# A change to a kernel

A Trainium2 kernel in raw Bass. Each change is traced through the code before it is run; then its result is given, and at the end why.

## The inputs

The reference program's inputs, by name, type and shape:

~~~text
x: float32 [32, 64, 1024]
itok_B_0_15: int32 [32]
itok_B_0_2: int32 [32]
itok_B_3_7: int32 [32]
L0_cond_weights: float32 [16, 64, 64]
L1_cond_weights: float32 [16, 64, 64]
L2_cond_W: float32 [1024, 1024]
L2_cond_lora_A: float32 [5, 1024, 32]
L2_cond_lora_B_w: float32 [1024, 32]
L3_cond_weight: float32 [8, 1024, 1024]
~~~

## The kernel

This version passes the check below. Parts that the changes do not touch are left out, as marked.

~~~python
import contextlib
import numpy as np
import concourse.bass as bass
from concourse import mybir
F32 = mybir.dt.float32
F32R = mybir.dt.float32r
I32 = mybir.dt.int32
ALU = mybir.AluOpType
ACT = mybir.ActivationFunctionType
AX = mybir.AxisListType
P = 128
B, T, D = 32, 64, 1024
NC_, NL, R, NA = 16, 5, 32, 8
KT = D // P
PAIRS = B // 2
CH = 4
CT = B * T // CH
CB = B // CH
CP = PAIRS // CH
SLOTS = B // 2 + NA // 2
SURE = B // 2
RAW = 4
RING = 12
UNIT = 2 * D
HALF = KT // 2
WARM = 26
BATCH0, BATCH1, SINGLE = (0, 5), (5, 5), (10, 1)
LOAD_A, LOAD_B = (11, 1), (12, 1)
THIS = (13, 4)
PLACE_A, PLACE_B, NEXT_A = (17, 2), (19, 2), (21, 2)
NEXT_B = PLACE_A
MORE = (23, 1)
WORD = 24
N_SLOTS, N_ACTIVE, ADAPTER = 0, 1, 2
HEAD = 16
C_E, C_S, C_B = 0, NA, NA + SLOTS
C_SIZE = C_B + B
def constants():
    small = np.zeros((1, C_SIZE), np.float32)
    small[0, C_E:C_E + NA] = np.arange(NA)
    small[0, C_S:C_S + SLOTS] = np.arange(SLOTS)
    small[0, C_B:C_B + B] = np.arange(B)
    before = np.tril(np.ones((B, B), np.float32), -1).reshape(1, B * B)
    eye = np.concatenate([np.eye(P), np.concatenate([np.eye(T)] * 2)], axis=1).astype(np.float32)
    return small, before, eye
def build(nc, xt, indices, w0t, w1, wt, lora_a, lora_b, w3t, small_c, before_c, eye_c, out):
    at = [1152]
    def sb(name, shape, dtype, offset=None):
        size = 4 * int(np.prod(shape[1:]))
        if offset is None:
            offset = at[0]
            at[0] += (size + 31) // 32 * 32
        return nc.alloc_sbuf_tensor_at(name, shape, dtype, offset=offset)
# ... lines 54 to 58 left out
    stage = sb("stage", [P, 2, D], F32)
    st = sb("st", [P, 2, 2, P], F32R)
# ... lines 61 to 77 left out
    before = xT[0:1, 1, 2 * CT:4 * CT]
# ... lines 79 to 81 left out
    def unit(g, part):
        return ring[:, g * UNIT + part * D:g * UNIT + (part + 1) * D]
    ps = [nc.alloc_psum_tensor(f"ps{i}", [P, 2, 512], F32) for i in range(4)]
    ps_low = ps[2]
    l2_banks = [ps[i][:, j, :] for i in (0, 1, 3) for j in range(2)]
    NB = len(l2_banks)
    def ps_l2(c, o):
        return l2_banks[(KT * c + o) % NB]
    def acc(i):
        return ps[(1, 3)[i % 2]]
    mixed_ps = [ps[0], ps[2]]
    sem = {}
    def s(name):
        if name not in sem:
            sem[name] = nc.alloc_semaphore(name)
        return sem[name]
    def x3_split(slot, k, start, n):
        at_slot = 2 * P * (slot % 2) + start
        return aT[:, 0, k, at_slot:at_slot + n]
    def r_tile(h):
        return aT[:, 1, 2 * h:2 * h + 2, :].rearrange("p k n -> p (k n)")
    tab = aT[:, 1, HALF:KT, :].rearrange("p k (c n) -> p (k c) n", n=P)
    def in_two(ap):
        return ap.rearrange("p (q n) -> p q n", q=2)
    def adapter_raw(t):
        return in_two(raw[:, t % RAW, :])
    def adapter_loaded(t, n):
        return s(f"raw{t % RAW}"), n * 32 + 16 * (t // RAW + 2)
    def w_unit(u):
        return u // 2, u % 2
    def w_raw(u):
        return half_w(raw[:, u, :] if u < RAW else late(u))
    def wait_w(eng, u):
        eng.wait_ge(s(f"raw{u}") if u < RAW else s(f"w_raw{u}"), 16)
    def wait_x(eng, c, k):
        if c == 0:
            eng.wait_ge(s(f"x0_{k}"), 16)
        else:
            eng.wait_ge(s(f"x_in{c}"), 32)
    def low_parts_of(part):
        return ps_low[:, :, :].rearrange("p a (j t n) -> p (a j) t n", t=2, n=P)[:, :, part, :]
    def of_batch(ap, h):
        return ap.rearrange("p (j h n) -> p j h n", h=2, n=T)[:, :, h, :]
    def a_raw_of(b):
        return a_raw[:, b % CB, :], s(f"a_raw{b % CB}"), 16 * (b // CB + 1)
    def w_diagonals(u):
        q, h = w_unit(u)
        return [k for k in (2 * q, 2 * q + 1) if k // HALF == h]
    def w_dst(u, part):
        q, h = w_unit(u)
        v = ring[:, :].rearrange("p (g t n) -> p g t n", t=2, n=D)
        return v[:, HALF * h:HALF * (h + 1), part, 256 * q:256 * (q + 1)]
    def slot_word(eng, slot):
        return eng.value_load(plan[0:1, HEAD + slot:HEAD + slot + 1], min_val=0, max_val=2 ** WORD - 1)
    def get(word, field):
        return (word >> field[0]) & (2 ** field[1] - 1)
    def batches(word):
        return [get(word, BATCH0), get(word, BATCH1)]
    def ring_place(eng, word, field):
        return nc.s_assert_within(eng.snap(get(word, field) * (HALF * UNIT)), 0, (RING - HALF) * UNIT)
    def head(eng, i, lo, hi):
        return eng.value_load(plan[0:1, i:i + 1], min_val=lo, max_val=hi)
    BEFORE3 = 8 * CH
    with nc.Block() as block:
        @block.sync
        def _(sp):
            xv = xt.rearrange("(k p) n -> p k n", p=P)
            wv = wt.rearrange("(k p) o -> p k o", p=P)
            def load_w(u):
                q, h = w_unit(u)
                sp.dma_start(w_raw(u), wv[:, HALF * h:HALF * (h + 1), 256 * q:256 * (q + 1)])\
                  .then_inc(s(f"raw{u}") if u < RAW else s(f"w_raw{u}"), 16)
            def load_x0(k):
                sp.dma_start(xT[:, k, 0:CT], xv[:, k, 0:CT]).then_inc(s(f"x0_{k}"), 16)
            def load_x(c):
                for h in range(2):
                    ks = slice(HALF * h, HALF * (h + 1))
                    sp.dma_start(xT[:, ks, CT * c:CT * (c + 1)], xv[:, ks, CT * c:CT * (c + 1)]).then_inc(s(f"x_in{c}"), 16)
            def load_a(b):
                if b >= CB:
                    sp.wait_ge(s("a_lo"), b - CB + 1)
                dst, loaded, _ = a_raw_of(b)
                l = sp.value_load(toks[0:1, 1, b:b + 1], min_val=0, max_val=NL - 1)
                sp.dma_start(dst, lora_a[bass.ds(l, 1), :, :].rearrange("a p n -> p (a n)")).then_inc(loaded, 16)
            sp.dma_start(w1_s, w1).then_inc(s("w1"), 16)
            sp.dma_start(w0_s, w0t).then_inc(s("w0"), 16)
# ... lines 168 to 176 left out
            for b in range(CB):
                load_a(b)
            sp.wait_ge(s("w_lo"), 1)
            sp.dma_start(b_raw, lora_b).then_inc(s("b_raw"), 16)
            for u in range(RAW, KT):
# ... lines 182 to 185 left out
            for b in range(CB, 3 * CB):
                load_a(b)
            sp.wait_ge(s("w_lo"), KT)
            sp.wait_ge(s("plan"), 1)
            load_x(2)
# ... lines 191 to 193 left out
            def load_adapter(n, t0):
                e = sp.value_load(plan[0:1, bass.ds(n + ADAPTER, 1)], min_val=0, max_val=NA - 1)
                for t in range(t0, t0 + HALF):
                    sp.wait_ge(s("w_lo"), n * KT + (t + KT - RAW + 1))
                    src = w3t[bass.ds(e, 1), t * P:(t + 1) * P, :].rearrange("a p (q n) -> p (a q) n", q=2)
                    sp.dma_start(adapter_raw(t), src).then_inc(s(f"raw{t % RAW}"), 16)
            def first_adapters(k, t0):
                e = head(sp, ADAPTER + k, 0, NA - 1)
                for t in range(t0, t0 + HALF):
                    sp.wait_ge(s("w_lo"), KT * k + t + KT - RAW + 1)
                    src = w3t[bass.ds(e, 1), t * P:(t + 1) * P, :].rearrange("a p (q n) -> p (a q) n", q=2)
                    sp.dma_start(adapter_raw(t), src).then_inc(s(f"raw{t % RAW}"), 16)
            def store(i, word):
                rows, single = batches(word), get(word, SINGLE)
                sp.wait_ge(s("staged"), 2 * (i + 1))
                with sp.If(single < 1):
                    for h in range(2):
                        sp.dma_start(out[bass.ds(rows[h], 1), :, :].rearrange("a t d -> (a t) d"),
                                     stage[h * T:(h + 1) * T, i % 2, :]).then_inc(s(f"stored{i}"), 16)
                with sp.If(single > 0):
                    for t in range(0, T, T // 2):
                        sp.dma_start(out[bass.ds(rows[0], 1), t:t + T // 2, :].rearrange("a t d -> (a t) d"),
                                     stage[t:t + T // 2, i % 2, :]).then_inc(s(f"stored{i}"), 16)
            n_slots, n_active = head(sp, N_SLOTS, SURE, SLOTS), head(sp, N_ACTIVE, 1, NA)
            sp.wait_ge(s("b_split"), 2)
            first_adapters(0, 0)
            first_adapters(0, HALF)
            with sp.If(n_active > 1):
                first_adapters(1, 0)
            def step(i, earlier):
                word = slot_word(sp, i)
                with sp.If(get(word, LOAD_A) > 0):
                    load_adapter(sp.snap(get(word, THIS)), HALF)
                with sp.If(get(word, MORE) > 0):
                    load_adapter(sp.snap(get(word, THIS) + 1), 0)
                if i:
                    store(i - 1, earlier)
                return word
            word = None
            for i in range(SURE):
                word = step(i, word)
            with contextlib.ExitStack() as nested:
                for i in range(SURE, SLOTS):
                    with sp.If(n_slots == i):
                        store(i - 1, word)
                    nested.enter_context(sp.If(n_slots > i))
                    word = step(i, word)
                store(SLOTS - 1, word)
            for i in range(SLOTS):
                if i < SURE:
                    sp.wait_ge(s(f"stored{i}"), 32)
                else:
                    with sp.If(n_slots > i):
                        sp.wait_ge(s(f"stored{i}"), 32)
        @block.gpsimd
        def _(pool):
            pool.memset(st[:, :, :, :].bitcast(F32), 0.0).then_inc(s("zeroed"), 1)
            pool.wait_ge(s("zeroed"), 1)
            pool.wait_ge(s("eye"), 16)
            as_f32 = lambda ap: ap.bitcast(F32)
            def adapter_eyes(t0, n):
                for t in range(t0, t0 + HALF):
                    pool.wait_ge(*adapter_loaded(t, n))
                    q, col = divmod(P * t, D // 2)
                    dst = adapter_raw(t)[:, q, col:col + P]
                    pool.tensor_tensor(dst, dst, eye[:, 0:P], ALU.add).then_inc(s("a_eye"), 1)
            def slot_lo(i, word, tiles=(0, KT)):
                which = batches(word)
                ks = slice(*tiles)
                before_it = 2 * i + 2 if i else 2 * (tiles[0] // HALF)
                for h in range(2):
                    pool.wait_ge(s("s_hi"), before_it + h + 1)
                    pool.tensor_tensor(x3_split(i, ks, P + h * T, T), xT[:, ks, bass.ds(which[h] * T, T)],
                                       as_f32(x3_split(i, ks, h * T, T)), ALU.subtract).then_inc(s("s_lo"), 1)
            def mixers(i, word):
                if i >= 2:
                    pool.wait_ge(s("mixed"), i - 1)
                elif i == 0:
                    pool.wait_ge(s("tab_lo"), 1)
                for h, b in enumerate(batches(word)):
                    c = pool.value_load(toks[0:1, 0, bass.ds(b, 1)], min_val=0, max_val=NC_ - 1)
                    own = slice(h * T, (h + 1) * T)
                    if i or h:
                        pool.wait_ge(s("st"), 4 * i + 2 * h)
                    pool.tensor_copy(st[:, i % 2, h, 0:T], as_f32(tab[:, bass.ds(c, 1), 0:T])).then_inc(s("st"), 1)
                    pool.wait_ge(s("st"), 4 * i + 2 * h + 1)
                    pool.tensor_copy(st[own, i % 2, h, T:P], as_f32(tab[own, bass.ds(c, 1), T:P])).then_inc(s("st"), 1)
                pool.wait_ge(s("st"), 4 * (i + 1))
            adapter_eyes(0, 0)
            word = slot_word(pool, 0)
# ... lines 284 to 287 left out
            def step(i, earlier, word):
                following = slot_word(pool, i + 1) if i + 1 < SLOTS else None
                if i + 1 < SURE:
                    slot_lo(i + 1, following)
                elif i + 1 < SLOTS:
                    with pool.If(n_slots > i + 1):
                        slot_lo(i + 1, following)
                if i == 0:
                    with pool.If(n_active > 1):
                        adapter_eyes(0, 1)
                mixers(i, word)
                for w in ([], [earlier, word])[i] if i < 2 else [word]:
                    with pool.If(get(w, LOAD_A) > 0):
                        adapter_eyes(HALF, pool.snap(get(w, THIS)))
                    with pool.If(get(w, MORE) > 0):
                        adapter_eyes(0, pool.snap(get(w, THIS) + 1))
                return word, following
# ... lines 305 to 312 left out
        def _(act):
            act.dma_start(eye[:, :], eye_c).then_inc(s("eye"), 16)
            act.dma_start(toks[:, :, :], indices).then_inc(s("toks"), 16)
            def w_hi(u):
                if w_diagonals(u):
                    act.wait_ge(s("w_eye"), sum(len(w_diagonals(v)) for v in range(u + 1)))
                else:
                    wait_w(act, u)
                act.activation(w_dst(u, 0), w_raw(u), ACT.Copy)\
                   .then_inc(s("w_hi"), 1)
            def a_hi(c, k):
                wait_x(act, c, k)
                if c:
                    act.wait_ge(s("steps"), KT * (c - 1) + k + 1)
                act.activation(aT[:, 0, k, :], xT[:, k, CT * c:CT * (c + 1)], ACT.Copy).then_inc(s("x_hi"), 1)
            def lora_hi(b):
                src, loaded, value = a_raw_of(b)
                act.wait_ge(loaded, value)
                act.wait_ge(s("low"), b // CB)
                act.activation(a_sel[:, b % CB // 2, :, b % 2, 0, :],
                               src.rearrange("p (k r) -> p k r", r=R), ACT.Copy).then_inc(s("a_hi"), 1)
            def low_out(c):
                act.wait_ge(s("low"), c + 1)
                act.activation(low[:, :].rearrange("p (j n) -> p j n", n=P), low_parts_of(1), ACT.Copy).then_inc(s("low_cols"), 1)
                act.wait_ge(s("low_sum"), c + 1)
                act.wait_ge(s("steps"), KT * c)
                for h, src, dst, n in ((0, 0, 0, 2), (1, 2, 2, 1), (1, 2, 0, 2), (0, 0, 3, 1), (1, 2, 3, 1)):
                    act.activation(of_batch(low_split[R * dst:R * (dst + n), :], h),
                                   of_batch(low[R * src:R * (src + n), :], h), ACT.Copy).then_inc(s("low_hi"), 1)
            def l2_out(c, o):
                if o < KT - 1:
                    act.wait_ge(s("l2"), (KT - 1) * c + o + 1)
                else:
                    act.wait_ge(s("steps"), KT * (c + 1))
                act.activation(xT[:, o, CT * c:CT * (c + 1)], ps_l2(c, o), ACT.Copy).then_inc(s("x3"), 1)
            w_hi(0)
            for k in range(HALF):
# ... lines 350 to 354 left out
            for h in range(2):
                act.activation(mix_tab[:, 512 * h:512 * (h + 1)], ps_low[:, h, :], ACT.Copy).then_inc(s("mix_tab"), 1)
            w_hi(2)
            w_hi(3)
            for b in range(CB):
                lora_hi(b)
            act.wait_ge(s("b_raw"), 16)
            act.activation(b_split[:, :], b_raw, ACT.Copy, scale=0.5).then_inc(s("b_split"), 1)
            def adapter_hi(t, dst, count8):
                act.wait_ge(s("a_eye"), count8 + (t + 1))
                act.activation(dst, adapter_raw(t), ACT.Copy).then_inc(s("w_hi"), 1)
            for c in range(CH):
                low_out(c)
# ... lines 368 to 385 left out
                if c + 1 < CH:
                    l2_out(c, KT - 1)
            def slot_hi(i, word, tiles=(0, KT)):
                which = batches(word)
                ks = slice(*tiles)
                act.wait_ge(s("steps"), BEFORE3 + (KT * (i - 1) if i else tiles[1] - KT))
                for h in range(2):
                    act.activation(x3_split(i, ks, h * T, T), xT[:, ks, bass.ds(which[h] * T, T)], ACT.Copy).then_inc(s("s_hi"), 1)
            def rows_hi(i):
                act.wait_ge(s("steps"), BEFORE3 + KT * (i + 1))
                if i:
                    act.wait_ge(s("mixed"), i)
                for h in range(2):
                    own = slice(h * T, (h + 1) * T)
                    act.activation(r_tile(h)[own, :], acc(i)[own, :, :].rearrange("p a n -> p (a n)"), ACT.Copy)\
                       .then_inc(s("r_hi"), 1)
            def mixed_cols(i, word):
                single = get(word, SINGLE)
                act.wait_ge(s("mixed"), i + 1)
                if i >= 2:
                    act.wait_ge(s(f"stored{i - 2}"), 32)
                with act.If(single < 1):
                    for h in range(2):
                        own, other = slice(h * T, (h + 1) * T), slice((1 - h) * T, (2 - h) * T)
                        act.activation(stage[own, i % 2, :], mixed_ps[h][other, :, :].rearrange("p a n -> p (a n)"), ACT.Copy)\
                           .then_inc(s("cols"), 1)
                with act.If(single > 0):
                    for n in range(2):
                        act.activation(stage[0:T, i % 2, 512 * n:512 * (n + 1)], mixed_ps[0][T:P, n, :], ACT.Copy)\
                           .then_inc(s("cols"), 1)
            act.wait_ge(s("plan"), 1)
            act.wait_ge(s("x3"), KT * CH - 1)
            word = slot_word(act, 0)
            slot_hi(0, word, (0, HALF))
            l2_out(CH - 1, KT - 1)
            act.wait_ge(s("x3"), KT * CH)
            slot_hi(0, word, (HALF, KT))
            for t in range(HALF, KT):
                adapter_hi(t, in_two(unit(t - HALF, 0)), 0)
                if t == HALF + 1:
                    slot_hi(1, slot_word(act, 1))
            act.activation(tab[:, :, 0:T], mix_tab.rearrange("p (c n) -> p c n", n=T), ACT.Copy).then_inc(s("tab_hi"), 1)
            n_slots = head(act, N_SLOTS, SURE, SLOTS)
            def adapter_part(i, word, flag, place, tiles):
                with act.If(get(word, flag) > 0):
                    count8 = act.snap(get(word, THIS) * KT)
                    off = ring_place(act, word, place)
                    for t in range(*tiles):
                        done = KT * (i - 1) + t + HALF + 1 if t < HALF else KT * i + t - HALF + 1
                        act.wait_ge(s("steps"), BEFORE3 + done)
                        adapter_hi(t, in_two(ring[:, bass.ds(off + t % HALF * UNIT, D)]), count8)
            def step(i, earlier, word):
                following = slot_word(act, i + 1) if i + 1 < SLOTS else None
                if i:
                    rows_hi(i - 1)
                if 0 < i < SURE - 1:
                    slot_hi(i + 1, following)
                elif i and i + 1 < SLOTS:
                    with act.If(n_slots > i + 1):
                        slot_hi(i + 1, following)
                if i == 1:
                    adapter_part(0, earlier, LOAD_A, NEXT_A, (0, HALF))
                    adapter_part(0, earlier, LOAD_B, NEXT_B, (HALF, KT))
                if i:
                    adapter_part(i, word, LOAD_A, NEXT_A, (0, HALF))
                    adapter_part(i, word, LOAD_B, NEXT_B, (HALF, KT))
                    mixed_cols(i - 1, earlier)
                return word, following
            def last(i, word):
                rows_hi(i)
                mixed_cols(i, word)
            earlier = None
            for i in range(SURE):
                earlier, word = step(i, earlier, word)
            with contextlib.ExitStack() as nested:
                for i in range(SURE, SLOTS):
                    with act.If(n_slots == i):
                        last(i - 1, earlier)
                    nested.enter_context(act.If(n_slots > i))
                    earlier, word = step(i, earlier, word)
                last(SLOTS - 1, earlier)
        @block.vector
        def _(dve):
# ... lines 469 to 472 left out
            v = w1_s.rearrange("p (c n) -> p c n", n=T)
            dve.tensor_tensor(v, v, eye[:, P:P + T].unsqueeze(1).to_broadcast([P, half, T]), ALU.add).then_inc(s("w01i"), 1)
            dve.wait_ge(s("w0"), 16)
            dve.tensor_tensor(w0_twice, w0_s.rearrange("p (c n) -> p c n", n=T).unsqueeze(2).to_broadcast([P, half, 2, T]),
                              eye[:, P:P + T].unsqueeze(1).unsqueeze(1).to_broadcast([P, half, 2, T]), ALU.add)\
               .then_inc(s("w01i"), 1)
            def w_eye(u):
                if w_diagonals(u):
                    wait_w(dve, u)
                q, h = w_unit(u)
                for k in w_diagonals(u):
                    dst = w_raw(u)[:, k - HALF * h, (k - 2 * q) * P:(k - 2 * q + 1) * P]
                    dve.tensor_tensor(dst, dst, eye[:, 0:P], ALU.add).then_inc(s("w_eye"), 1)
            def w_lo(u):
                dve.wait_ge(s("w_hi"), u + 1)
                dve.tensor_tensor(w_dst(u, 1), w_raw(u), as_f32(w_dst(u, 0)), ALU.subtract).then_inc(s("w_lo"), 1)
            def w_pair(u):
                w_eye(u)
                w_eye(u + 1)
                w_lo(u)
                w_lo(u + 1)
            def a_lo(c, k):
                dve.wait_ge(s("x_hi"), KT * c + k + 1)
                dve.tensor_tensor(aT[:, 1, k, :], xT[:, k, CT * c:CT * (c + 1)], as_f32(aT[:, 0, k, :]), ALU.subtract)\
                   .then_inc(s("x_lo"), 1)
            def lora_lo(b):
                dve.wait_ge(s("a_hi"), b + 1)
                v = a_sel[:, b % CB // 2, :, b % 2, :, :]
                dve.tensor_tensor(v[:, :, 1, :], a_raw_of(b)[0].rearrange("p (k r) -> p k r", r=R),
                                  as_f32(v[:, :, 0, :]), ALU.subtract).then_inc(s("a_lo"), 1)
            def low_parts(c):
                v = low[:, :].rearrange("p (j n) -> p j n", n=P)
                dve.wait_ge(s("low_cols"), c + 1)
                dve.tensor_tensor(v, low_parts_of(0), v, ALU.add).then_inc(s("low_sum"), 1)
                for h, src in ((0, 0), (1, 2)):
                    dve.wait_ge(s("low_hi"), 5 * c + h + 1)
                    rows = slice(R * src, R * (src + 1))
                    dve.tensor_tensor(of_batch(low_split[2 * R:3 * R, :], h), of_batch(low[rows, :], h),
                                      as_f32(of_batch(low_split[rows, :], h)), ALU.subtract).then_inc(s("low_lo"), 1)
            def make_plan():
                steps = []
                def do(emit, *args):
                    steps.append((emit, args))
                used = [C_SIZE]
                def cells(n):
                    used[0] += n
                    assert used[0] <= D
                    return small[:, used[0] - n:used[0]]
                def rows(ap, n, m):
                    return ap.unsqueeze(1).to_broadcast([1, n, m])
                def cols(ap, n, m):
                    return ap.unsqueeze(2).to_broadcast([1, n, m])
                def grid(i, n, m):
                    return tmp[i][:, 0:n * m].rearrange("o (n m) -> o n m", m=m)
                def tt(dst, a, b, op):
                    do(dve.tensor_tensor, dst, a, b, op)
                def ts(dst, a, k1, op1, k2=None, op2=None):
                    do(dve.tensor_scalar, dst, a, k1, k2, *((op1,) if op2 is None else (op1, op2)))
                def total(dst, src):
                    do(dve.reduce_sum, dst, src, AX.X)
                def weighted(dst, g, weights, n, m, spare=1):
                    tt(grid(spare, n, m), g, weights, ALU.mult)
                    total(dst, grid(spare, n, m))
# ... lines 536 to 562 left out
                S = SLOTS
# ... lines 564 to 592 left out
                def put(field, src, factor=1.0):
                    do(dve.scalar_tensor_tensor, word, src, factor * 2.0 ** field[0], word, ALU.mult, ALU.add)
# ... lines 595 to 621 left out
                return steps
            def take(steps, done, n):
                for emit, args in steps[done:done + n]:
                    dve.wait_ge(s("chain"), done)
                    done += 1
                    emit(*args).then_inc(s("plan" if done == len(steps) else "chain"), 1)
                return done
            w_eye(0)
# ... lines 630 to 640 left out
            dve.scalar_tensor_tensor(b_split[3 * R:, :], b_raw[3 * R:, :], 0.5, as_f32(b_split[3 * R:, :]),
                                     ALU.mult, ALU.subtract).then_inc(s("b_split"), 1)
            def adapter_lo(tiles, n, unit_of):
                for t in range(*tiles):
                    dve.wait_ge(s("w_hi"), n * KT + (KT + t + 1))
                    dve.tensor_tensor(in_two(unit_of(t, 1)), adapter_raw(t), as_f32(in_two(unit_of(t, 0))), ALU.subtract)\
                       .then_inc(s("w_lo"), 1)
            steps, done = make_plan(), 0
            for c in range(CH):
# ... lines 650 to 668 left out
            n_slots = head(dve, N_SLOTS, SURE, SLOTS)
            def rows_lo(i):
                for h in range(2):
                    own, other = slice(h * T, (h + 1) * T), slice((1 - h) * T, (2 - h) * T)
                    dve.wait_ge(s("r_hi"), 2 * i + h + 1)
                    dve.tensor_tensor(r_tile(h)[other, :], acc(i)[own, :, :].rearrange("p a n -> p (a n)"),
                                      as_f32(r_tile(h)[own, :]), ALU.subtract).then_inc(s("r_lo"), 1)
            def mixed_sum(i, word):
                single = get(word, SINGLE)
                with dve.If(single < 1):
                    for h in range(2):
                        own = slice(h * T, (h + 1) * T)
                        dve.wait_ge(s("cols"), 2 * i + h + 1)
                        dst = stage[own, i % 2, :]
                        dve.tensor_tensor(dst, mixed_ps[h][own, :, :].rearrange("p a n -> p (a n)"), dst, ALU.add)\
                           .then_inc(s("staged"), 1)
                with dve.If(single > 0):
                    for n in range(2):
                        dve.wait_ge(s("cols"), 2 * i + n + 1)
                        dst = stage[0:T, i % 2, 512 * n:512 * (n + 1)]
                        dve.tensor_tensor(dst, mixed_ps[0][0:T, n, :], dst, ALU.add).then_inc(s("staged"), 1)
            def adapter_part(word, flag, place, tiles):
                with dve.If(get(word, flag) > 0):
                    n = dve.snap(get(word, THIS))
                    off = ring_place(dve, word, place)
                    adapter_lo(tiles, n, lambda t, part: ring[:, bass.ds(off + t % HALF * UNIT + part * D, D)])
            def step(i, earlier, word):
                following = slot_word(dve, i + 1) if i + 1 < SLOTS else None
                if i:
                    rows_lo(i - 1)
                if i == 1:
                    adapter_part(earlier, LOAD_A, NEXT_A, (0, HALF))
                    adapter_part(earlier, LOAD_B, NEXT_B, (HALF, KT))
                if i:
                    adapter_part(word, LOAD_A, NEXT_A, (0, HALF))
                    adapter_part(word, LOAD_B, NEXT_B, (HALF, KT))
                    mixed_sum(i - 1, earlier)
                return word, following
            def last(i, word):
                rows_lo(i)
                mixed_sum(i, word)
            earlier, word = None, slot_word(dve, 0)
            for i in range(SURE):
                earlier, word = step(i, earlier, word)
            with contextlib.ExitStack() as nested:
                for i in range(SURE, SLOTS):
                    with dve.If(n_slots == i):
                        last(i - 1, earlier)
                    nested.enter_context(dve.If(n_slots > i))
                    earlier, word = step(i, earlier, word)
                last(SLOTS - 1, earlier)
        @block.tensor
        def _(pe):
# ... lines 722 to 725 left out
            for g in range(2):
                rows = slice(g * T, (g + 1) * T)
                for c in range(NC_ // 2):
                    last = pe.matmul(ps_low[:, g, T * c:T * (c + 1)],
                                     w0_twice[rows, c, :, :].rearrange("p h n -> p (h n)"),
                                     w1_s[rows, T * c:T * (c + 1)], start=True, stop=True)
                last.then_inc(s("mm"), 1)
            def main(c, o, start, stop, tiles=(0, KT)):
                dst = ps_l2(c, o)
                if start and tiles[0] == 0:
                    place_free(c, o)
                for k in range(*tiles):
                    if c == 0 and o % 2 == 0 and k % HALF == 0:
                        pe.wait_ge(s("w_lo"), 2 * (o // 2) + k // HALF + 1)
                    if o == 0:
                        pe.wait_ge(s("x_lo"), KT * c + k + 1)
# ... lines 742 to 745 left out
                    if o == KT - 1:
                        last.then_inc(s("steps"), 1)
                return last
            def place_free(c, o):
                n = KT * c + o
                if n >= NB:
                    pe.wait_ge(s("x3"), n - NB + 1)
            def low_rank(c):
                if c:
                    pe.wait_ge(s("low_sum"), c)
                else:
                    pe.wait_ge(s("mix_tab"), 2)
                for j in range(CP):
                    pe.wait_ge(s("a_lo"), CB * c + 2 * (j + 1))
                    for k in range(KT):
                        last = pe.matmul(ps_low[:, j // 2, 2 * P * (j % 2):2 * P * (j % 2 + 1)],
                                         a_sel[:, j, k, :, :, :].rearrange("p h t r -> p (h t r)"),
                                         aT[:, :, k, P * j:P * (j + 1)], start=(k == 0), stop=(k == KT - 1))
                last.then_inc(s("low"), 1)
            def delta(c, o, start, stop):
                if start:
                    place_free(c, o)
                return pe.matmul(ps_l2(c, o), b_split[:, P * o:P * (o + 1)], low_split[:, :], start=start, stop=stop)
            for c in range(CH):
# ... lines 770 to 781 left out
                for o in range(3):
                    delta(c, o, False, True).then_inc(s("l2"), 1)
                for o in range(3, KT):
                    last = delta(c, o, True, False)
                    if c == CH - 1 and o == KT - 1:
                        last.then_inc(s("delta"), 1)
                    last = main(c, o, False, True)
                    if o < KT - 1:
                        last.then_inc(s("l2"), 1)
            def slot_record(i):
                word = slot_word(pe, i)
                return (pe.snap(get(word, THIS) * KT), [ring_place(pe, word, f) for f in (PLACE_A, PLACE_B)],
                        get(word, SINGLE))
            def products(i, mine, passes, half):
                count8, offs, _ = mine
                for k in range(HALF * half, HALF * (half + 1)):
                    if i == 0 and k == HALF:
                        pe.wait_ge(s("s_lo"), 4)
                    pe.wait_ge(s("w_lo"), count8 + (k + 1))
                    off = offs[half] + (k % HALF) * UNIT
                    for j, (start, part) in enumerate(passes):
                        for n in range(2):
                            last = pe.matmul(acc(i)[:, n, :], x3_split(i, k, start, P),
                                             ring[:, bass.ds(off + (part * D + n * 512), 512)],
                                             start=(k == 0 and j == 0),
                                             stop=(k == KT - 1 and j == len(passes) - 1))
                    last.then_inc(s("steps"), 1)
            def mix(i, single):
                pe.wait_ge(s("st"), 4 * (i + 1))
                pe.wait_ge(s("r_lo"), 2 * (i + 1))
                if i:
                    pe.wait_ge(s("staged"), 2 * i)
                def product(h, dst, start, stop):
                    for n in range(2):
                        last = pe.matmul(dst[:, n, :], st[:, i % 2, h, :], r_tile(h)[:, 512 * n:512 * (n + 1)],
                                         start=start, stop=stop)
                    return last
                with pe.If(single < 1):
                    product(0, mixed_ps[0], True, True)
                    product(1, mixed_ps[1], True, True).then_inc(s("mixed"), 1)
                with pe.If(single > 0):
                    product(0, mixed_ps[0], True, False)
                    product(1, mixed_ps[0], False, True).then_inc(s("mixed"), 1)
            def slot(i, earlier, mine):
                pe.wait_ge(s("s_lo"), 2 * i + 4 if i else 2)
                if i >= 2:
                    pe.wait_ge(s("r_lo"), 2 * (i - 1))
                for half in range(2):
                    with pe.If(mine[2] < 1):
                        products(i, mine, ((0, 0), (0, 1), (P, 0)), half)
                    with pe.If(mine[2] > 0):
                        products(i, mine, ((T, 0), (T, 1)), half)
                    if half == 0 and i + 1 < SLOTS:
                        following = slot_record(i + 1)
                    if i and half == 0:
                        mix(i - 1, earlier[2])
                return mine, following if i + 1 < SLOTS else None
            pe.wait_ge(s("plan"), 1)
            n_slots = head(pe, N_SLOTS, SURE, SLOTS)
            earlier, mine = None, slot_record(0)
            for i in range(SURE):
                earlier, mine = slot(i, earlier, mine)
            with contextlib.ExitStack() as nested:
                for i in range(SURE, SLOTS):
                    with pe.If(n_slots == i):
                        mix(i - 1, earlier[2])
                    nested.enter_context(pe.If(n_slots > i))
                    earlier, mine = slot(i, earlier, mine)
                mix(SLOTS - 1, earlier[2])
_OUT = (B, T, D)
def kernel(x, itok_B_0_15, itok_B_0_2, itok_B_3_7, L0_cond_weights, L1_cond_weights, L2_cond_W,
           L2_cond_lora_A, L2_cond_lora_B_w, L3_cond_weight):
    import concourse.bacc as bacc
    from concourse.bass_utils import run_bass_kernel_spmd
    lay = np.ascontiguousarray
    small, before, eye = constants()
    w0 = np.asarray(L0_cond_weights).transpose(2, 0, 1)
    w1 = np.asarray(L1_cond_weights).transpose(1, 0, 2)
    la = np.asarray(L2_cond_lora_A).reshape(NL, KT, P, R).transpose(0, 2, 1, 3)
    lb = np.asarray(L2_cond_lora_B_w).transpose(1, 0)
    arrays = {
        "xt": lay(np.asarray(x).reshape(B * T, D).T),
        "indices": lay(np.stack([np.asarray(i) for i in (itok_B_0_15, itok_B_0_2, itok_B_3_7)]).reshape(1, 3, B)),
        "w0t": lay(w0.reshape(T, 2, D // 2).transpose(1, 0, 2).reshape(P, D // 2)),
        "w1": lay(w1.reshape(T, 2, D // 2).transpose(1, 0, 2).reshape(P, D // 2)),
        "wt": lay(np.asarray(L2_cond_W).transpose(1, 0)),
        "lora_a": lay(la.reshape(NL, P, KT * R)),
        "lora_b": lay(np.concatenate([lb] * (P // R), axis=0)),
        "w3t": lay(np.asarray(L3_cond_weight).transpose(0, 2, 1)),
        "small_c": small, "before_c": before, "eye_c": eye,
    }
    nc = bacc.Bacc("TRN2", target_bir_lowering=False, num_devices=1, dynamic_dma_scratch_size=1024)
    args = {n: nc.dram_tensor(n, a.shape, mybir.dt.from_np(a.dtype), kind="ExternalInput").ap() for n, a in arrays.items()}
    args["out"] = nc.dram_tensor("out", _OUT, F32, kind="ExternalOutput").ap()
    build(nc, **args)
    return run_bass_kernel_spmd(nc, [arrays], core_ids=[0]).results[0]["out"]
~~~

## The check

Each version is built for the chip and then run in the instruction-level simulator with its race detector on. The run must end, and the outputs must be finite and agree with the reference within bounds. A version can fail by a data race, a semaphore race, a deadlock, NaN or inf, wrong values, a read of memory that it has not written, or a refusal by the build. The simulator fills memory that was never written with NaN and refuses most reads of bytes that still belong to an earlier tile.

## Change 1, to the kernel above

~~~diff
--- before.py
+++ after.py
@@ -19,6 +19,7 @@
 CP = PAIRS // CH
 SLOTS = B // 2 + NA // 2
 SURE = B // 2
+ENDS = SURE - 1
 RAW = 4
 RING = 12
 UNIT = 2 * D
@@ -30,6 +31,7 @@
 PLACE_A, PLACE_B, NEXT_A = (17, 2), (19, 2), (21, 2)
 NEXT_B = PLACE_A
 MORE = (23, 1)
+MIX_AT = 6
 WORD = 24
 N_SLOTS, N_ACTIVE, ADAPTER = 0, 1, 2
 HEAD = 16
@@ -142,6 +144,8 @@
     def head(eng, i, lo, hi):
         return eng.value_load(plan[0:1, i:i + 1], min_val=lo, max_val=hi)
     BEFORE3 = 8 * CH
+    def out_half(row, n, rows=slice(0, T)):
+        return out[bass.ds(row, 1), rows, 512 * n:512 * (n + 1)].rearrange("a t d -> (a t) d")
     with nc.Block() as block:
         @block.sync
         def _(sp):
@@ -210,10 +214,21 @@
                     for h in range(2):
                         sp.dma_start(out[bass.ds(rows[h], 1), :, :].rearrange("a t d -> (a t) d"),
                                      stage[h * T:(h + 1) * T, i % 2, :]).then_inc(s(f"stored{i}"), 16)
-                with sp.If(single > 0):
+                with sp.Else():
                     for t in range(0, T, T // 2):
                         sp.dma_start(out[bass.ds(rows[0], 1), t:t + T // 2, :].rearrange("a t d -> (a t) d"),
                                      stage[t:t + T // 2, i % 2, :]).then_inc(s(f"stored{i}"), 16)
+            def store_last(i, word):
+                rows, single = batches(word), get(word, SINGLE)
+                with sp.If(single < 1):
+                    for n in range(2):
+                        sp.wait_ge(s("end_staged"), 2 * n + 1)
+                        sp.dma_start(out_half(rows[0], n), stage[0:T, i % 2, 512 * n:512 * (n + 1)]).then_inc(s("end"), 16)
+                with sp.Else():
+                    first = slice(0, T // 2)
+                    for n in range(2):
+                        sp.wait_ge(s("end_staged"), n + 1)
+                        sp.dma_start(out_half(rows[0], n, first), stage[first, i % 2, 512 * n:512 * (n + 1)]).then_inc(s("end"), 16)
             n_slots, n_active = head(sp, N_SLOTS, SURE, SLOTS), head(sp, N_ACTIVE, 1, NA)
             sp.wait_ge(s("b_split"), 2)
             first_adapters(0, 0)
@@ -235,16 +250,17 @@
             with contextlib.ExitStack() as nested:
                 for i in range(SURE, SLOTS):
                     with sp.If(n_slots == i):
-                        store(i - 1, word)
+                        store_last(i - 1, word)
                     nested.enter_context(sp.If(n_slots > i))
                     word = step(i, word)
-                store(SLOTS - 1, word)
-            for i in range(SLOTS):
-                if i < SURE:
+                store_last(SLOTS - 1, word)
+            for i in range(SLOTS - 1):
+                if i < SURE - 1:
                     sp.wait_ge(s(f"stored{i}"), 32)
                 else:
-                    with sp.If(n_slots > i):
+                    with sp.If(n_slots > i + 1):
                         sp.wait_ge(s(f"stored{i}"), 32)
+            sp.wait_ge(s("end"), 64)
         @block.gpsimd
         def _(pool):
             pool.memset(st[:, :, :, :].bitcast(F32), 0.0).then_inc(s("zeroed"), 1)
@@ -409,7 +425,7 @@
                         own, other = slice(h * T, (h + 1) * T), slice((1 - h) * T, (2 - h) * T)
                         act.activation(stage[own, i % 2, :], mixed_ps[h][other, :, :].rearrange("p a n -> p (a n)"), ACT.Copy)\
                            .then_inc(s("cols"), 1)
-                with act.If(single > 0):
+                with act.Else():
                     for n in range(2):
                         act.activation(stage[0:T, i % 2, 512 * n:512 * (n + 1)], mixed_ps[0][T:P, n, :], ACT.Copy)\
                            .then_inc(s("cols"), 1)
@@ -452,8 +468,37 @@
                     mixed_cols(i - 1, earlier)
                 return word, following
             def last(i, word):
-                rows_hi(i)
-                mixed_cols(i, word)
+                rows, single = batches(word), get(word, SINGLE)
+                if i:
+                    act.wait_ge(s("mixed"), i)
+                for n in range(2):
+                    act.wait_ge(s("left"), i - ENDS + 1) if n == 0 else act.wait_ge(s("steps"), BEFORE3 + KT * (i + 1))
+                    for h in range(2):
+                        own = slice(h * T, (h + 1) * T)
+                        act.activation(r_tile(h)[own, 512 * n:512 * (n + 1)], acc(i)[own, n, :], ACT.Copy).then_inc(s("end_hi"), 1)
+                    if n == 0:
+                        last_cols(i, single, 0)
+                last_cols(i, single, 1)
+                with act.If(single < 1):
+                    for n in range(2):
+                        act.wait_ge(s("end_staged"), 2 * n + 2)
+                        act.dma_start(out_half(rows[1], n), stage[T:P, i % 2, 512 * n:512 * (n + 1)]).then_inc(s("end"), 16)
+                with act.Else():
+                    second = slice(T // 2, T)
+                    for n in range(2):
+                        act.wait_ge(s("end_staged"), n + 1)
+                        act.dma_start(out_half(rows[0], n, second), stage[second, i % 2, 512 * n:512 * (n + 1)]).then_inc(s("end"), 16)
+            def last_cols(i, single, n):
+                cols = slice(512 * n, 512 * (n + 1))
+                act.wait_ge(s("end_mixed"), n + 1)
+                if n == 0:
+                    act.wait_ge(s(f"stored{i - 2}"), 32)
+                with act.If(single < 1):
+                    for h in range(2):
+                        own, other = slice(h * T, (h + 1) * T), slice((1 - h) * T, (2 - h) * T)
+                        act.activation(stage[own, i % 2, cols], mixed_ps[h][other, n, :], ACT.Copy).then_inc(s("end_cols"), 1)
+                with act.Else():
+                    act.activation(stage[0:T, i % 2, cols], mixed_ps[0][T:P, n, :], ACT.Copy).then_inc(s("end_cols"), 1)
             earlier = None
             for i in range(SURE):
                 earlier, word = step(i, earlier, word)
@@ -682,7 +727,7 @@
                         dst = stage[own, i % 2, :]
                         dve.tensor_tensor(dst, mixed_ps[h][own, :, :].rearrange("p a n -> p (a n)"), dst, ALU.add)\
                            .then_inc(s("staged"), 1)
-                with dve.If(single > 0):
+                with dve.Else():
                     for n in range(2):
                         dve.wait_ge(s("cols"), 2 * i + n + 1)
                         dst = stage[0:T, i % 2, 512 * n:512 * (n + 1)]
@@ -705,8 +750,29 @@
                     mixed_sum(i - 1, earlier)
                 return word, following
             def last(i, word):
-                rows_lo(i)
-                mixed_sum(i, word)
+                single = get(word, SINGLE)
+                for n in range(2):
+                    cols = slice(512 * n, 512 * (n + 1))
+                    for h in range(2):
+                        own, other = slice(h * T, (h + 1) * T), slice((1 - h) * T, (2 - h) * T)
+                        dve.wait_ge(s("end_hi"), 2 * n + h + 1)
+                        dve.tensor_tensor(r_tile(h)[other, cols], acc(i)[own, n, :], as_f32(r_tile(h)[own, cols]),
+                                          ALU.subtract).then_inc(s("end_lo"), 1)
+                    if n == 0:
+                        last_sum(i, single, 0)
+                last_sum(i, single, 1)
+            def last_sum(i, single, n):
+                cols = slice(512 * n, 512 * (n + 1))
+                with dve.If(single < 1):
+                    for h in range(2):
+                        own = slice(h * T, (h + 1) * T)
+                        dve.wait_ge(s("end_cols"), 2 * n + h + 1)
+                        dst = stage[own, i % 2, cols]
+                        dve.tensor_tensor(dst, mixed_ps[h][own, n, :], dst, ALU.add).then_inc(s("end_staged"), 1)
+                with dve.Else():
+                    dve.wait_ge(s("end_cols"), n + 1)
+                    dst = stage[0:T, i % 2, cols]
+                    dve.tensor_tensor(dst, mixed_ps[0][0:T, n, :], dst, ALU.add).then_inc(s("end_staged"), 1)
             earlier, word = None, slot_word(dve, 0)
             for i in range(SURE):
                 earlier, word = step(i, earlier, word)
@@ -792,50 +858,77 @@
                 word = slot_word(pe, i)
                 return (pe.snap(get(word, THIS) * KT), [ring_place(pe, word, f) for f in (PLACE_A, PLACE_B)],
                         get(word, SINGLE))
-            def products(i, mine, passes, half):
+            def products(i, mine, passes, tiles, ns, first):
                 count8, offs, _ = mine
-                for k in range(HALF * half, HALF * (half + 1)):
+                for k in range(*tiles):
                     if i == 0 and k == HALF:
                         pe.wait_ge(s("s_lo"), 4)
-                    pe.wait_ge(s("w_lo"), count8 + (k + 1))
-                    off = offs[half] + (k % HALF) * UNIT
+                    if first:
+                        pe.wait_ge(s("w_lo"), count8 + (k + 1))
+                    off = offs[k // HALF] + (k % HALF) * UNIT
                     for j, (start, part) in enumerate(passes):
-                        for n in range(2):
+                        for n in ns:
                             last = pe.matmul(acc(i)[:, n, :], x3_split(i, k, start, P),
                                              ring[:, bass.ds(off + (part * D + n * 512), 512)],
                                              start=(k == 0 and j == 0),
                                              stop=(k == KT - 1 and j == len(passes) - 1))
-                    last.then_inc(s("steps"), 1)
+                    if ns[-1] == 1:
+                        last.then_inc(s("steps"), 1)
+                    elif k == KT - 1:
+                        last.then_inc(s("left"), 1)
+            def slot_part(i, mine, tiles, ns, first):
+                with pe.If(mine[2] < 1):
+                    products(i, mine, ((0, 0), (0, 1), (P, 0)), tiles, ns, first)
+                with pe.Else():
+                    products(i, mine, ((T, 0), (T, 1)), tiles, ns, first)
             def mix(i, single):
                 pe.wait_ge(s("st"), 4 * (i + 1))
                 pe.wait_ge(s("r_lo"), 2 * (i + 1))
                 if i:
                     pe.wait_ge(s("staged"), 2 * i)
-                def product(h, dst, start, stop):
-                    for n in range(2):
-                        last = pe.matmul(dst[:, n, :], st[:, i % 2, h, :], r_tile(h)[:, 512 * n:512 * (n + 1)],
-                                         start=start, stop=stop)
-                    return last
                 with pe.If(single < 1):
-                    product(0, mixed_ps[0], True, True)
-                    product(1, mixed_ps[1], True, True).then_inc(s("mixed"), 1)
-                with pe.If(single > 0):
-                    product(0, mixed_ps[0], True, False)
-                    product(1, mixed_ps[0], False, True).then_inc(s("mixed"), 1)
+                    mixed(i, 0, 0, True, True, (0, 1))
+                    mixed(i, 1, 1, True, True, (0, 1)).then_inc(s("mixed"), 1)
+                with pe.Else():
+                    mixed(i, 0, 0, True, False, (0, 1))
+                    mixed(i, 1, 0, False, True, (0, 1)).then_inc(s("mixed"), 1)
+            def mixed(i, h, dst, start, stop, ns):
+                for n in ns:
+                    last = pe.matmul(mixed_ps[dst][:, n, :], st[:, i % 2, h, :], r_tile(h)[:, 512 * n:512 * (n + 1)],
+                                     start=start, stop=stop)
+                return last
+            def mix_last(i, single, n):
+                if n == 0:
+                    pe.wait_ge(s("st"), 4 * (i + 1))
+                    pe.wait_ge(s("staged"), 2 * i)
+                pe.wait_ge(s("end_lo"), 2 * n + 2)
+                with pe.If(single < 1):
+                    mixed(i, 0, 0, True, True, (n,))
+                    mixed(i, 1, 1, True, True, (n,)).then_inc(s("end_mixed"), 1)
+                with pe.Else():
+                    mixed(i, 0, 0, True, False, (n,))
+                    mixed(i, 1, 0, False, True, (n,)).then_inc(s("end_mixed"), 1)
             def slot(i, earlier, mine):
                 pe.wait_ge(s("s_lo"), 2 * i + 4 if i else 2)
                 if i >= 2:
                     pe.wait_ge(s("r_lo"), 2 * (i - 1))
-                for half in range(2):
-                    with pe.If(mine[2] < 1):
-                        products(i, mine, ((0, 0), (0, 1), (P, 0)), half)
-                    with pe.If(mine[2] > 0):
-                        products(i, mine, ((T, 0), (T, 1)), half)
-                    if half == 0 and i + 1 < SLOTS:
+                following = None
+                if i < ENDS:
+                    slot_part(i, mine, (0, HALF), (0, 1), True)
+                    following = slot_record(i + 1)
+                    if i:
+                        mix(i - 1, earlier[2])
+                    slot_part(i, mine, (HALF, KT), (0, 1), True)
+                else:
+                    slot_part(i, mine, (0, KT), (0,), True)
+                    if i + 1 < SLOTS:
                         following = slot_record(i + 1)
-                    if i and half == 0:
-                        mix(i - 1, earlier[2])
-                return mine, following if i + 1 < SLOTS else None
+                    mix(i - 1, earlier[2])
+                    slot_part(i, mine, (0, MIX_AT), (1,), False)
+                    with pe.If(n_slots == i + 1):
+                        mix_last(i, mine[2], 0)
+                    slot_part(i, mine, (MIX_AT, KT), (1,), False)
+                return mine, following
             pe.wait_ge(s("plan"), 1)
             n_slots = head(pe, N_SLOTS, SURE, SLOTS)
             earlier, mine = None, slot_record(0)
@@ -844,10 +937,10 @@
             with contextlib.ExitStack() as nested:
                 for i in range(SURE, SLOTS):
                     with pe.If(n_slots == i):
-                        mix(i - 1, earlier[2])
+                        mix_last(i - 1, earlier[2], 1)
                     nested.enter_context(pe.If(n_slots > i))
                     earlier, mine = slot(i, earlier, mine)
-                mix(SLOTS - 1, earlier[2])
+                mix_last(SLOTS - 1, earlier[2], 1)
 _OUT = (B, T, D)
 def kernel(x, itok_B_0_15, itok_B_0_2, itok_B_3_7, L0_cond_weights, L1_cond_weights, L2_cond_W,
            L2_cond_lora_A, L2_cond_lora_B_w, L3_cond_weight):
~~~

### Trace

1. Hunks in order.
- Constants `ENDS` = 15 and `MIX_AT` = 6; helper `out_half`, a 512-column piece of an output row.
- SP: `If(single > 0)` becomes `Else`. `store_last` replaces the final `store`, with semaphores `end_staged` and `end`. The closing waits become `stored0..stored18` plus `end` at 64.
- ACT: `Else` in `mixed_cols`. `last` is split by column half over `r_tile`, `acc(i)`, `stage` and `mixed_ps`, with `left`, `end_hi`, `end_mixed` and `end_cols`, and issues output DMAs.
- DVE: `Else`; `last` and `last_sum` are split likewise, with `end_lo` and `end_staged`.
- PE: `products` takes tiles and column halves. Slots 15 and up run n=0 over all k, then `mix(i-1)`, then n=1 with `mix_last(i, ..., 0)` at k=6. The tail is `mix_last(..., 1)`.

2. Control flow of `Else`. `single` is a one-bit field, (10, 1), so `single < 1` and its complement cover exactly the old pair of tests. Each `Else` follows its `If` directly, and neither body contains another `If`. Does raw `engine.Else()` exist? The printed lines do not show it and the Trainium skill does not say; nothing visible makes it illegal.

3. PE products for early slots. For i=0, `slot_part(0, mine, (0, 4), (0, 1), True)` gives k=0..3, `off = offs[0] + k*UNIT`, and one `steps` increment per k since `ns[-1] == 1`. The second call gives k=4..7 with `offs[1]`, and the `s_lo` 4 wait at k=4. Slot 7 has the same form, with `mix(6)` between halves. Slot 14 also gives 8 steps. The old order is preserved.

4. PE products at i=15. Pass n=0 runs k=0..7 with `start` at k=0, j=0 and `stop` at k=7. `steps` is not incremented, and `left` becomes 1 at k=7. Pass n=1 restarts at k=0 with its own `start` in `acc(15)[:, 1, :]`. `acc` is [P, 2, 512] fp32, so each n is one 2 KiB bank and the two groups never clear each other's bits. `steps` gains 6 in (0, 6) and 2 in (6, 8). Skipping `w_lo` with `first=False` is sound, because the n=0 pass waited for every k on this same engine.

5. Can the n=0 pass over all eight k wait for weights that themselves need this slot's `steps`? `products` waits `w_lo >= THIS*8 + k + 1`. The first 8 counts belong to W, so these are adapter THIS-1. `adapter_part` waits `w_hi` at `n*KT + (KT+t+1)` with n=THIS, which is the next adapter. Its B half waits `KT*i + t - HALF + 1`, or 1..4 steps into slot i, for a later slot. Slot 16's B half thus needs at most slot 15's fourth step, issued before slot 16. No cycle.

6. Is a ring place overwritten between the n=0 and n=1 reads? Next B goes into PLACE_A after steps 1..4 of slot i. Those steps now come in the n=1 pass, after that k's n=0 reads too. NEXT_A waits for the second-half steps of slot i-1. Both releases come after the last read. `slot_hi(i+1)` waits for `BEFORE3 + 8*i`, all of slot i-1, before rewriting its x buffer, so this also holds.

7. `mix(i-1)` now sits after a whole n=0 pass. At i=16 it wants `st` 64, `r_lo` 32 and `staged` 30. ACT and DVE make the rows of slot 15 at the start of step 16. `staged` 30 comes from `mixed_sum(14)` in DVE step 15, whose adapter waits reach only slot 15's `steps`, already issued. Pool's `mixers(15)` wants `mixed` 14. No wait needs slot 16's n=1 pass.

8. Last slot L=15 (`n_slots` 16). ACT waits `mixed` 15, so `mix(14)` has finished reading `r_tile`, then `left` 1. For L=19 it waits `left` 5, and slots 15..19 each gave one. ACT reads `acc(L)` bank 0 while PE writes bank 1: no collision. ACT's h=1 copy may overlap DVE's h=0 subtraction in bank 0, but partitions 64–127 and 0–63 are different quadrants, which the PSUM page of the Trainium skill allows.

9. `mix_last(15, ..., 0)` waits `st` 64, `staged` 30 and `end_lo` 2. `staged` 30 closes all reads of both `mixed_ps` halves by `mixed_sum(14)`. Each of those followed ACT's corresponding `cols` copy, including the opposite rows. `end_lo` 2 implies `end_hi` 2, so `r_tile(0)` and `r_tile(1)` columns 0..511 are complete on all rows. ACT and DVE later write columns 512..1023, disjoint from this read. If a LOAD_B were set in the last word, DVE would need only 4 steps before `mixed_sum(14)`, and PE has issued 6. The deciding plan words are left out, but this bound does not depend on them.

10. Circular waits at the end? PE issues n=1 for k<6, then `mix_last` 0 needs `end_lo` 2, which needs `end_hi` 2, which needs `left`. ACT's `last_cols(…, 0)` waits `end_mixed` 1. PE finishes k=6,7 without ACT, giving steps `BEFORE3 + 128`. ACT then writes `end_hi` 3,4, DVE gives `end_lo` 3,4 after `last_sum` 0, PE makes `end_mixed` 2, and `last_cols` 1 proceeds. The chain ends.

11. `stage[:, 1, :]` at L=15: who still reads it? Slot 13's DMA; `last_cols` waits `stored13` at 32, and n=1 follows on ACT. Each DVE sum waits for the ACT copy of the same bytes: `end_cols` 2n+h+1 for pairs, n+1 for single. In `mixed_ps`, ACT reads the rows opposite to DVE's, or another tile. PE's n=1 mix writes bank 1 while bank 0 is read.

12. Output DMAs. For pairs, `end_staged` takes 1,2,3,4 in the order n0h0, n0h1, n1h0, n1h1. SP waits 1 and 3 for rows 0..63; ACT waits 2 and 4 for rows 64..127. For single, both wait 1 and 2 and send time rows 0..31 and 32..63 of `rows[0]`. Shapes are [64, 512] or [32, 512] on both sides. Each path makes four DMAs, 16 each, total 64. Two queues share `end`, but its only wait is the complete sum, so partial completions cannot meet it early.

13. Closing waits. Is any store unawaited? With `n_slots` 16, `stored0..14` are waited unconditionally and 15 goes through `end`. With 18, `stored15` (18>16) and `stored16` (18>17) are waited, `stored17` is not, and slot 17 uses `end`. With 20, `stored18` is waited. Each awaited store was issued by `step(i+1)`.

14. Removed increments: the final slot no longer raises `mixed`, `r_hi`, `r_lo`, `cols` or `staged`. Pool's greatest `mixed` wait is i-1 for slot i, reached by `mix(i-2)`. SP's last `staged` wait is 2L, raised by `mixed_sum(L-1)`. PE's nested tail calls `mix_last(i-1, earlier[2], 1)` with `earlier` being slot i-1's record. Seven new semaphores come beside the names printed. New compute operands keep the former engines and memories: PSUM is only read by ACT and DVE here, and each DVE sum or subtraction has one PSUM input.

15. Forecast: no fault was found. The riskiest new access is ACT and DVE reading `acc(L)` bank 0 during the n=1 products; `left` on the last n=0 matmul and the one-bank-per-n layout close it. Reuse of `mixed_ps` is closed by `staged` 2*i. What remains open is the builder's handling of `Else` and the omitted plan code. A pass is expected.

Verdict before the run: it passes the check (chance of passing: 86 in 100).

### Result

The version passed the check.

## Why change 1 passed

A near version failed with a data race:

~~~text
RaceCondition: Single-core race (core 0)
WRITE(stage_53) without proper synchronization with prior op READ(stage_53) that updates stored14 to 16, but this WRITE only waited on stored14 >= 0. The prior op is SDMA packets on HWDGE queue of SP (qSPDynamicHW) engines 0,1,2,3,4,5,6,7,8,9,10,11,12,13,14,15 (#127 on engine 0).
Prior Instruction I-3440 :  SP DMACopy out=[dt.float32@out_set:R[SP_tmp_3438][[1024, 64], [1, 1024]], R64[SP_bcreg1_lo:SP_bcreg1_hi]] in=[dt.float32@stage_53_set:[[2048, 64], [1, 1024]], R64[SP_bcreg1_lo:SP_bcreg1_hi]] queue=qSPDynamicHW mode=Copy oob_is_err=True cce_op=AluOpType.bypass single_packet=False ant_dge_precooked=False  update:S[stored14]+=16
[cut]
~~~

From that version to this one (the hunks that bear on the fault; 10 others are left out):

~~~diff
--- before.py
+++ after.py
@@ -482,15 +484,19 @@
                         act.wait_ge(s("end_staged"), 2 * n + 2)
                         act.dma_start(out_half(rows[1], n), stage[T:P, i % 2, 512 * n:512 * (n + 1)]).then_inc(s("end"), 16)
-                with act.If(single > 0):
-                    act.wait_ge(s("end_staged"), 2)
-                    act.dma_start(out_half(rows[0], 1), stage[0:T, i % 2, 512:1024]).then_inc(s("end"), 16)
+                with act.Else():
+                    second = slice(T // 2, T)
+                    for n in range(2):
+                        act.wait_ge(s("end_staged"), n + 1)
+                        act.dma_start(out_half(rows[0], n, second), stage[second, i % 2, 512 * n:512 * (n + 1)]).then_inc(s("end"), 16)
             def last_cols(i, single, n):
                 cols = slice(512 * n, 512 * (n + 1))
                 act.wait_ge(s("end_mixed"), n + 1)
+                if n == 0:
+                    act.wait_ge(s(f"stored{i - 2}"), 32)
                 with act.If(single < 1):
                     for h in range(2):
                         own, other = slice(h * T, (h + 1) * T), slice((1 - h) * T, (2 - h) * T)
                         act.activation(stage[own, i % 2, cols], mixed_ps[h][other, n, :], ACT.Copy).then_inc(s("end_cols"), 1)
-                with act.If(single > 0):
+                with act.Else():
                     act.activation(stage[0:T, i % 2, cols], mixed_ps[0][T:P, n, :], ACT.Copy).then_inc(s("end_cols"), 1)
             earlier = None
~~~

The easiest place to break was the reuse of `stage[:, i % 2, :]`. The kernel's `last` called `mixed_cols`, whose `act.wait_ge(s(f"stored{i - 2}"), 32)` holds ACT's writes until slot i-2's output DMAs have read that parity. Change 1 takes the final slot out of `mixed_cols`. `last_cols` therefore needs its own wait: `if n == 0: act.wait_ge(s(f"stored{i - 2}"), 32)`. It stands before the first write, and n=1 follows on ACT. DVE's sums follow ACT's copies through `end_cols`.

The near version lacks those two lines. Its message names a read of `stage_53` by an SP DMA that updates `stored14`, and a write that "only waited on stored14 >= 0". The DMA's 64 rows of 1024 fit the paired `store(14, word)`. Slot 14 has parity 0, so the write is likely `last_cols` of slot 16, the last one when `n_slots` is 17; the writer's own line is cut. `end_mixed` and `staged` say that PE and DVE are done, not that slot i-2's output DMAs have read.

The deciding rule comes from the code and the message. The DMA page adds that only the full increment shows a DMA finished; two DMAs of 16 make the 32. SP issues `store(i - 2)` in `step(i - 1)`, so the wait can be met. The other changed lines also differ between the versions, but the message ties to this wait alone.

On a chip. No chip run of this version is shown, and a pass in the simulator leaves that open.

The trace in hindsight. The forecast was right. Step 11 decided it: it asks who still reads `stage[:, 1, :]` and closes with `stored13` at 32 for L=15, the counterpart of `stored14` for L=16. Step 15 ranks `acc(L)` bank 0 as the riskiest access, while the near version broke at `stage`. Recounted: `st` 64, `r_lo` 32 and `staged` 30 for `mix(15)`, `left` 5 at L=19, `end` 4 × 16 = 64, seven new semaphores. Step 5's "for a later slot" rests on the left-out plan; step 2 left the builder's `Else` open. The pass settles that `Else` builds and that no deadlock arose on the schedule run; other values of `n_slots` are not shown as run.

To carry over. When a final iteration is split out of a shared helper into its own code, list every wait the helper held, above all the one that keeps a double buffer from being rewritten before the output DMAs of two iterations earlier have read it.
